# A change to a kernel

A Trainium2 kernel in raw Bass. Each change is traced through the code before it is run; then its result is given, and at the end why.

## The inputs

From the reference program:

~~~python
kernel_name = 'mk_macaron_d2_jaxref_r8_be6ae6'
~~~

The reference program's inputs, by name, type and shape:

~~~text
L0_attn_x: float32 [16, 512, 128]
L0_attn_WQ: float32 [128, 128]
L0_attn_WK: float32 [128, 128]
L0_attn_WV: float32 [128, 128]
L0_ffn_Wg: float32 [128, 8]
L0_ffn_bg: float32 [8]
L0_ffn_W1: float32 [8, 128, 512]
L0_ffn_b1: float32 [8, 512]
L0_ffn_W2: float32 [8, 512, 128]
L0_ffn_b2: float32 [8, 128]
L1_attn_W_in: float32 [512, 128]
L1_attn_conv_w1: float32 [256, 4]
L1_attn_conv_b1: float32 [256]
L1_attn_conv_w2: float32 [256, 4]
L1_attn_conv_b2: float32 [256]
L1_attn_conv_gates: float32 [2]
L1_attn_W_x: float32 [96, 256]
L1_attn_W_dt: float32 [256, 64]
L1_attn_b_dt: float32 [256]
L1_attn_A_log: float32 [256, 16]
L1_attn_D_param: float32 [256]
L1_attn_W_out: float32 [128, 256]
L1_ffn_gate_w: float32 [128, 8]
L1_ffn_w1: float32 [8, 128, 512]
L1_ffn_b1: float32 [8, 512]
L1_ffn_w2: float32 [8, 512, 128]
L1_ffn_b2: float32 [8, 128]
L1_ffn_gamma: float32 [128]
L1_ffn_beta: float32 [128]
~~~

## The kernel

This version passes the check below. Parts that the changes do not touch are left out, as marked.

~~~python
import concourse.bass as bass
from concourse import mybir
from contextlib import ExitStack
F32 = mybir.dt.float32
BF16 = mybir.dt.bfloat16
I32 = mybir.dt.int32
U32 = mybir.dt.uint32
ALU = mybir.AluOpType
ACT = mybir.ActivationFunctionType
AX = mybir.AxisListType
P = 128
BATCH, SEQ, D = 16, 512, 128
TOKENS = BATCH * SEQ
TILES = TOKENS // P
SEQ_TILES = SEQ // P
EXPERTS, TOPK, HIDDEN = 8, 2, 512
FT = HIDDEN // P
BLOCK = 256
BANK = 512
RING = 4
CAPACITY = -(-12 * TOKENS * TOPK // (10 * EXPERTS))
NBLK = TOKENS * TOPK // BLOCK + EXPERTS
REGION = 2 * TOKENS + BLOCK
DUMP = EXPERTS * REGION
ROW = D + 1 + TOPK
NOWHERE = TOPK * TOKENS
SPREAD = BLOCK // P
SIGN = EXPERTS
BASE = SIGN + TOPK * EXPERTS
MIDDLE = BASE + TOPK * EXPERTS
EIGHT = MIDDLE + EXPERTS
NUMBER = EIGHT + EXPERTS
SMALL = NUMBER + NBLK
PACK = HIDDEN + FT * D + FT
EPS = 1e-5
NEG = -1e30
SCALE = D ** -0.5
INNER, STATES, RANK, TAPS = 256, 16, 64, 4
DT = INNER // P
PAD = 2 * (TAPS - 1)
class Chain:
    def __init__(self, eng, sem):
        self.eng, self.sem, self.n, self.base = eng, sem, 0, None
    def turn(self, i, per, turns):
        self.base, self.start, self.per, self.turns = i * per, self.n, per, turns
    def leave(self):
        assert self.n - self.start == self.per, (self.n - self.start, self.per)
        self.n = self.start + self.per * self.turns
        self.base = None
    def link(self, ins):
        ins.then_inc(self.sem, 1)
        self.n += 1
        at = self.n
        yield
        self.eng.wait_ge(self.sem, at if self.base is None else self.base + at)
    def __call__(self, ins):
        straight(self.link(ins))
def straight(*parts):
    for part in parts:
        for _ in part:
            pass
def then(*parts):
    for part in parts:
        yield from part
def weave(*parts):
    parts = list(parts)
    while parts:
        for part in list(parts):
# ... lines 69 to 85 left out
class Stage:
    def __init__(self, nc, name):
        self.nc, self.name, self.ctx, self.sems = nc, name, ExitStack(), []
    def sem(self, n):
        self.sems.append(self.nc.alloc_semaphore(f"{self.name}_{n}"))
        return self.sems[-1]
    def sb(self, n, shape, dtype=F32):
        return self.ctx.enter_context(self.nc.sbuf_tensor(f"{self.name}_{n}", shape, dtype))
# ... lines 94 to 107 left out
def sequences(eng, body, chain=None, links=0, steps=BATCH, tail=1):
    turns = (steps - 3 - tail) // 2
    for s in range(3):
        body(s, s % 2, s // 2, s == 0, False)
    with eng.Fori(0, turns) as i:
        if chain is not None:
            chain.turn(i, links, turns)
        body(i * 2 + 3, 1, i + 1, False, False)
        body(i * 2 + 4, 0, i + 2, False, False)
        if chain is not None:
            chain.leave()
    for s in range(steps - tail, steps):
        body(s, s % 2, s // 2, False, s == steps - 1)
class Norm:
    def __init__(self, st, k, name, double=False, tiles=SEQ_TILES, cut=None):
        self.k, self.w, self.cut = k, 2 if double else 1, cut or (lambda s: (s * tiles, tiles))
        self.asked, self.logged, self.rooted, self.begun = (st.sem(f"{name}_{n}") for n in ("asked", "logged", "rooted", "begun"))
        self.stats = st.sb(f"{name}_stats", [P, tiles, 6])
        self.scaled = st.sem(f"{name}_scaled")
        self.mean, self.odd, self.var, self.shift, self.back = (st.sb(f"{name}_{n}", [P, tiles]) for n in ("mean", "odd", "var", "shift", "back"))
        self.shifted, self.root, self.newton, self.rstd = (st.sb(f"{name}_{n}", [P, self.w, tiles]) for n in ("shifted", "root", "newton", "rstd"))
    def dve_stats(self, nc, chain, s):
        chain.eng.sem_inc(self.begun, 1)
# ... lines 131 to 134 left out
        yield from chain.link(last)
        nc.vector.tensor_tensor(m, st[:, :, 1], st[:, :, 4], ALU.add)
        nc.vector.tensor_tensor(v, st[:, :, 2], st[:, :, 5], ALU.add)
        yield from chain.link(nc.vector.tensor_tensor(o, st[:, :, 1], st[:, :, 4], ALU.subtract))
        nc.vector.tensor_scalar(m, m, 0.5, None, ALU.mult)
        yield from chain.link(nc.vector.scalar_tensor_tensor(out=o, in0=o, scalar=0.25, in1=o, op0=ALU.mult, op1=ALU.mult))
        yield from chain.link(nc.vector.scalar_tensor_tensor(out=v, in0=v, scalar=1.0 / D, in1=o, op0=ALU.mult, op1=ALU.add))
# ... lines 142 to 145 left out
    def act_root(self, nc, act, s):
# ... lines 147 to 150 left out
        nc.scalar.activation(self.root[:, :, 0:T], self.root[:, :, 0:T], ACT.Exp, scale=-0.5).then_inc(self.rooted, 1)
    def dve_finish(self, nc, dve, chain, s):
# ... lines 153 to 155 left out
        yield from chain.link(nc.vector.scalar_tensor_tensor(out=newton, in0=root, scalar=-0.5, in1=root, op0=ALU.mult, op1=ALU.mult))
        yield from chain.link(nc.vector.tensor_tensor(newton, newton, shifted, ALU.mult))
        yield from chain.link(nc.vector.scalar_tensor_tensor(out=rstd, in0=newton, scalar=1.5, in1=root, op0=ALU.add, op1=ALU.mult))
# ... lines 159 to 161 left out
    def act_apply(self, nc, act, out, s):
        t0, T = self.cut(s)
        act.wait_ge(self.scaled, s + 1)
        for j in range(T):
            last = nc.scalar.activation(out[:, j, 0:D], rows_of(self.k.X, t0 + j), ACT.Identity, bias=self.shift[:, j:j + 1], scale=self.rstd[:, self.w - 1, j:j + 1])
        return last
class Router:
    def __init__(self, st, k, first, psT, psL, psP, sizes=None):
# ... lines 170 to 174 left out
        self.normed, self.flipped, self.turned, self.scored, self.centred = map(st.sem, ("r_normed", "r_flipped", "r_turned", "r_scored", "r_centred"))
        self.exped, self.chosen, self.placed, self.rowed, self.taken = map(st.sem, ("r_exped", "r_chosen", "r_placed", "r_rowed", "r_taken"))
        self.scattered = [st.sem(f"r_scattered{i}") for i in range(1 if self.whole else 2)]
        self.zeroed, self.tabled, self.counted = st.sem("r_zeroed"), st.sem("r_tabled"), st.sem("r_counted")
        self.xn = st.sb("r_xn", places + [ROW])
        self.xnT = st.sb("r_xnT", [P, T * P])
        self.L, self.prob, self.work = (st.sb(f"r_{n}", [P, T, EXPERTS]) for n in ("L", "prob", "work"))
        self.top, self.inv = st.sb("r_top", [P, T]), st.sb("r_inv", [P, T])
# ... lines 183 to 189 left out
    def cut(self, s):
        return (sum(self.sizes[:s]), self.sizes[s]) if self.whole else (s * self.tiles, self.tiles)
# ... lines 192 to 202 left out
    def dve_0(self, nc, dve, chain, s, b, turn):
        k, n = self.k, self.norm
        t0, T = self.cut(s)
        yield from n.dve_finish(nc, dve, chain, s)
        last = n.dve_scales(nc, s)
        if not self.first:
            yield from chain.link(nc.vector.scalar_tensor_tensor(out=n.back[:, 0:T], in0=n.mean[:, 0:T], scalar=-0.5, in1=n.rstd[:, 0, 0:T], op0=ALU.mult, op1=ALU.mult))
# ... lines 210 to 220 left out
    def act_back(self, nc, act, s):
        n = self.norm
        t0, T = self.cut(s)
        for j in range(T):
            x = rows_of(self.k.X, t0 + j)
            nc.scalar.activation(x, x, ACT.Identity, bias=n.back[:, j:j + 1], scale=n.rstd[:, 0, j:j + 1])
# ... lines 227 to 232 left out
    def pe_1b(self, nc, pe, s, b):
# ... lines 234 to 237 left out
        last.then_inc(self.scored, 1)
    def act_1(self, nc, act, s, b):
        n = self.cut(s)[1] * P
        act.wait_ge(self.flipped, s + 1)
        if self.first:
            nc.scalar.activation(self.xnT[:, 0:n], self.psT(b)[:, 0:n], ACT.Copy).then_inc(self.turned, 1)
        else:
            nc.scalar.activation(self.xnT[:, 0:n], self.psT(b)[:, 0:n], ACT.Identity, scale=self.k.gamma[:, :], bias=self.k.beta[:, :]).then_inc(self.turned, 1)
# ... lines 246 to 249 left out
    def dve_2a(self, nc, dve, chain, s, b):
        T = self.cut(s)[1]
        L, top, src = self.L[:, 0:T, :], self.top[:, 0:T], self.psL(b)[:, 0:T * EXPERTS].rearrange("p (t e) -> p t e", t=T)
        dve.wait_ge(self.scored, s + 1)
        if self.first:
            yield from chain.link(nc.vector.tensor_tensor(L, src, self.k.bg[:, :].rearrange("p (a e) -> p a e", a=1).to_broadcast([P, T, EXPERTS]), ALU.add))
            src = L
        yield from chain.link(nc.vector.tensor_reduce(top, src, AX.X, ALU.max))
        nc.vector.tensor_tensor(L, src, self.wide(top, T), ALU.subtract).then_inc(self.centred, 1)
    def act_2(self, nc, act, s):
        T = self.cut(s)[1]
        act.wait_ge(self.centred, s + 1)
        nc.scalar.activation(self.prob[:, 0:T, :], self.L[:, 0:T, :], ACT.Exp).then_inc(self.exped, 1)
    def dve_2b(self, nc, dve, chain, s, b):
        T = self.cut(s)[1]
        k, prob, work, hot, top, inv = self.k, self.prob[:, 0:T, :], self.work[:, 0:T, :], self.hot[:, 0:T, :], self.top[:, 0:T], self.inv[:, 0:T]
        rank = k.small[:, 0:EXPERTS].rearrange("p (a e) -> p a e", a=1).to_broadcast([P, T, EXPERTS])
        dve.wait_ge(self.exped, s + 1)
        for c in range(TOPK):
            h, pv = hot[:, :, c * EXPERTS:(c + 1) * EXPERTS], self.pv[:, c, 0:T]
            yield from chain.link(nc.vector.tensor_reduce(pv, prob, AX.X, ALU.max))
            yield from chain.link(nc.vector.tensor_tensor(work, prob, self.wide(pv, T), ALU.is_equal))
            yield from chain.link(nc.vector.tensor_tensor(work, work, rank, ALU.mult))
            yield from chain.link(nc.vector.tensor_reduce(top, work, AX.X, ALU.max))
            yield from chain.link(nc.vector.tensor_tensor(h, work, self.wide(top, T), ALU.is_equal))
            if c == 0:
                yield from chain.link(nc.vector.scalar_tensor_tensor(out=prob, in0=h, scalar=-4.0, in1=prob, op0=ALU.mult, op1=ALU.add))
        nc.vector.tensor_tensor(self.hot_bf[:, 0:T, :], hot, self.all4(k.small[:, SIGN:SIGN + TOPK * EXPERTS], T), ALU.mult).then_inc(self.chosen, 1)
        yield from chain.link(nc.vector.tensor_tensor(inv, self.pv[:, 0, 0:T], self.pv[:, 1, 0:T], ALU.add))
        yield from chain.link(nc.vector.reciprocal(inv, inv))
# ... lines 280 to 290 left out
    def dve_2c(self, nc, dve, chain, s, b):
# ... lines 292 to 294 left out
        yield from chain.link(nc.vector.tensor_tensor(pos, psP[:, 0:T * W].rearrange("p (t c) -> p t c", t=T), self.all4(self.run[:, :], T), ALU.add))
        nc.vector.tensor_tensor(self.run[:, :], psP[:, T * W:(T + 1) * W], self.run[:, :], ALU.add).then_inc(self.counted, 1)
        yield from chain.link(nc.vector.tensor_tensor(pos, pos, self.hot[:, 0:T, :], ALU.mult))
        yield from chain.link(nc.vector.tensor_reduce(row, pos.rearrange("p t (c e) -> p t c e", c=TOPK), AX.X, ALU.add))
# ... lines 299 to 301 left out
    def links(self):
        return (3, 2, 11 + 2, 3) if self.first else (3 + 1, 1, 11 + 2, 3)
# ... lines 304 to 308 left out
    def pool_one(self, pool, s, b, i):
        if i == 0:
            pool.wait_ge(self.rowed, s + 1)
            pool.sem_inc(self.taken, 1)
        pool.indirect_dma_start(out=self.k.xslots[:, :], out_offset=bass.IndirectOffsetOnAxis(ap=self.ids(s, b)[:, i:i + 1].bitcast(U32), axis=0),
                                in_=self.rows(s, b)[:, i // 2, :], in_offset=None, bounds_check=self.last_row, oob_is_err=False).then_inc(self.scattered[0 if self.whole else b], 16)
    def dve_tables(self, nc, dve, chain, st):
        k, E = self.k, EXPERTS
        names = "n1 start length nblk end before ones".split()
        n1, start, length, nblk, end, before, ones = (st.sb(f"r_{n}", [P, E]) for n in names)
        count_i = st.sb("r_count_i", [P, E], I32)
        owner, late = (st.sb(f"r_{n}", [P, NBLK, E]) for n in ("owner", "late"))
        of_block, row_f = st.sb("r_of_block", [P, NBLK]), st.sb("r_row_f", [P, NBLK])
        middle = k.small[:, MIDDLE:MIDDLE + E]
        per_block = lambda v: v.rearrange("p (a e) -> p a e", a=1).to_broadcast([P, NBLK, E])
        number = k.small[:, NUMBER:NUMBER + NBLK]
        numbers = number.rearrange("p (n a) -> p n a", a=1).to_broadcast([P, NBLK, E])
        counts = st.sb("r_counts", [P, TOPK * E])
        first_n, second_n = counts[:, 0:E], counts[:, E:2 * E]
        chain(nc.vector.tensor_tensor(counts[:, :], self.run[:, :], k.small[:, BASE:BASE + TOPK * E], ALU.subtract))
        chain(nc.vector.tensor_tensor(counts[:, :], counts[:, :], k.small[:, SIGN:SIGN + TOPK * E], ALU.mult))
# ... lines 330 to 360 left out
        chain(nc.vector.tensor_tensor(late[:, :, :], owner[:, :, :], per_block(k.small[:, EIGHT:EIGHT + E]), ALU.mult))
# ... lines 362 to 369 left out
    def sp_pads(self, nc, sp, empty, cleared):
        sp.wait_ge(self.tabled, 1)
        sp.wait_ge(cleared, 1)
# ... lines 373 to 375 left out
        for r in at:
            sp.dma_start(self.k.xslots[bass.ds(r, BLOCK), :].rearrange("(p r) d -> p (r d)", p=P), empty).then_inc(self.zeroed, 16)
# ... lines 378 to 380 left out
def clear_rows(nc, rows):
    rows = rows.rearrange("p (r d) -> p r d", d=ROW)
# ... lines 383 to 385 left out
class Take:
    def __init__(self, st, k, source, tiles=SEQ_TILES, cut=None):
        self.k, self.source, self.cut = k, source, cut or (lambda s: (s * tiles, tiles))
        self.arrived = [st.sem(f"t_arrived{i}") for i in range(2)]
        self.taken, self.summed = st.sem("t_taken"), st.sem("t_summed")
# ... lines 391 to 397 left out
    def pe(self, nc, pe, s, b, turn, out):
# ... lines 399 to 405 left out
        last.then_inc(self.summed, 1)
    def dve_sum(self, nc, dve, s, total):
        t0, T = self.cut(s)
        x = self.k.X[:, bass.ds(t0, T), :]
        dve.wait_ge(self.summed, s + 1)
        nc.vector.tensor_tensor(x, x, total[:, 0:T * D].rearrange("p (a d) -> p a d", a=T), ALU.add).then_inc(self.taken, 1)
        dve.wait_ge(self.taken, s + 1)
    def dve(self, nc, dve, chain, s, b, turn):
# ... lines 414 to 416 left out
        for c in range(TOPK):
            yield from chain.link(nc.vector.tensor_tensor(x, x, self.store[:, b, 0:T, c * D:(c + 1) * D], ALU.add))
        dve.sem_inc(self.taken, 1)
STEPS = [SEQ_TILES, SEQ_TILES] + [2 * SEQ_TILES] * (TILES // SEQ_TILES // 2 - 1)
def route_stage(nc, k, name, source, first, x=None, here=(), blank=(), w=None):
    with Stage(nc, name) as st:
        st.sems.extend(here)
        psT, psL, psP = st.pb("psT", [P, 2 * SEQ_TILES * P]), st.pb("psL", [P, 2, BANK]), st.pb("psP", [P, BANK])
        R = Router(st, k, first, lambda b: psT[:, :], lambda b: psL[:, b % 2, :], lambda b: psP[:, :], STEPS)
        G = Take(st, k, source, max(STEPS), R.cut) if source is not None else None
        psG = st.pb("psG", [P, 2 * SEQ_TILES * D]) if G else None
        empty = st.sb("empty", [P, SPREAD * ROW])
        blanked, linked, cleared, loaded, gated, exped = map(st.sem, ("blanked", "linked", "cleared", "loaded", "gated", "exped"))
# ... lines 430 to 436 left out
        def _(dve):
# ... lines 438 to 440 left out
            clear_rows(nc, empty[:, :]).then_inc(cleared, 1)
# ... lines 442 to 459 left out
            if w:
# ... lines 461 to 468 left out
                dve.wait_ge(exped, 2)
# ... lines 470 to 476 left out
        def _(act):
# ... lines 478 to 487 left out
            if w:
                act.wait_ge(loaded, 7 * 16)
                nc.scalar.activation(k.A[:, :, :], k.col[:, :, 4:], ACT.Exp).then_inc(exped, 1)
                act.wait_ge(gated, 1)
                nc.scalar.activation(k.gates[:, :], k.gates[:, :], ACT.Exp).then_inc(exped, 1)
# ... lines 493 to 513 left out
        def _(sp):
# ... lines 515 to 521 left out
            if blank:
                sp.wait_ge(cleared, 1)
# ... lines 524 to 529 left out
            R.sp_pads(nc, sp, empty[:, :], cleared)
            if blank:
                sp.wait_ge(blanked, 16 * len(blank))
def end_stage(nc, k, source, out):
    with Stage(nc, "end") as st:
        G = Take(st, k, source)
        linked, added, saved = st.sem("linked"), st.sem("added"), st.sem("saved")
        block = st.block()
        @block.vector
        def _(dve):
            chain = Chain(dve, linked)
            def one(s, b, turn, first, last):
                straight(G.dve(nc, dve, chain, s, b, turn))
                dve.sem_inc(added, 1)
            sequences(dve, one, chain, 2 * TOPK)
# ... lines 545 to 549 left out
        def _(act):
            for s in range(BATCH):
                act.wait_ge(added, s + 1)
                act.dma_start(out[s * SEQ:(s + 1) * SEQ, :].rearrange("(t p) d -> p t d", p=P), k.X[:, s * 4:s * 4 + 4, :]).then_inc(saved, 16)
            act.wait_ge(saved, BATCH * 16)
def load_rows(eng, k, x, here, s):
    t0, T = sum(STEPS[:s]), STEPS[s]
    eng.dma_start(k.X[:, t0:t0 + T, :], x[t0 * P:(t0 + T) * P, :].rearrange("(t p) d -> p t d", p=P)).then_inc(here[s], 16)
def load_stage(nc, k, x, here, consts, l0_bg, gate_w, gamma, beta):
    with Stage(nc, "load") as st:
        loaded, zeroed, cleared = map(st.sem, ("loaded", "zeroed", "cleared"))
        empty = st.sb("empty", [P, SPREAD * ROW])
        token_i, slot_i = st.sb("token_i", [P, TILES], I32), st.sb("slot_i", [P, SPREAD], I32)
        raw = st.sb("raw", [P, 3 * P])
        counted = st.sem("counted")
        block = st.block()
        @block.gpsimd
        def _(pool):
            nc.gpsimd.iota(token_i[:, :], pattern=[[TOPK * P, TILES]], base=0, channel_multiplier=TOPK)
            nc.gpsimd.iota(slot_i[:, :], pattern=[[1, SPREAD]], base=0, channel_multiplier=SPREAD).then_inc(counted, 1)
        @block.sync
        def _(sp):
            wide = lambda v: v.rearrange("(a e) -> a e", a=1)
            for dst, src in ((raw[:, :], consts[:, P:4 * P]), (k.ident[:, :], consts[:, 0:P]), (k.small[:, :], consts[:, 36 * P:]),
# ... lines 574 to 580 left out
        def _(act):
            act.wait_ge(cleared, 1)
            act.dma_start(k.xslots[DUMP:DUMP + BLOCK, :].rearrange("(p r) d -> p (r d)", p=P), empty[:, :]).then_inc(zeroed, 16)
            act.wait_ge(zeroed, 16)
        @block.vector
        def _(dve):
            nc.vector.memset(k.ones[:, :], 1.0)
            clear_rows(nc, empty[:, :]).then_inc(cleared, 1)
# ... lines 589 to 595 left out
def blocks_stage(nc, k, name, pack, down_bias, gelu, target, affine=False):
    with Stage(nc, name) as st:
        sem, sb, pb = st.sem, st.sb, st.pb
        w_ready = [sem(f"w_ready{i}") for i in range(RING)]
        x_ready = [sem(f"x_ready{i}") for i in range(RING)]
        stored = [sem(f"stored{i}") for i in range(RING)]
        x_flipped, xT_ready, h_summed, h_ready, y_summed, y_biased, y_ready, weighed, g_ready, sent = map(
            sem, ("x_flipped", "xT_ready", "h_summed", "h_ready", "y_summed", "y_biased", "y_ready", "weighed", "g_ready", "sent"))
        W = sb("W", [P, RING, PACK])
        b2 = sb("b2", [P, RING, 1, D])
        xs = sb("xs", [P, RING, SPREAD, ROW])
        to_row = sb("to_row", [P, RING, SPREAD], I32)
        first_g, gate = sb("first_g", [P, 2, SPREAD]), sb("gate", [P, 2, SPREAD])
        xT = sb("xT", [P, 2, BLOCK])
        H = sb("H", [P, 2, FT, BLOCK])
        yr = sb("yr", [P, RING, SPREAD, D])
# ... lines 612 to 644 left out
        def _(pool):
            last_row = pool.to_reg(NOWHERE - 1)
            def one(j, q, t):
                pool.wait_ge(y_ready, j + 1)
                pool.sem_inc(sent, 1)
                for s in range(SPREAD):
# ... lines 651 to 653 left out
            for q in range(RING):
                pool.wait_ge(stored[q], TURNS * SPREAD * 16)
        @block.tensor
        def _(pe):
            def flip_in(j, q, t):
                pe.wait_ge(x_ready[q], t * 16 + 16)
                for s in range(SPREAD):
                    last = nc.tensor.transpose(psX[:, s * P:(s + 1) * P], xs[:, q, s, 0:D], k.ident[:, :])
                last.then_inc(x_flipped, 1)
            def one(j, q, t):
# ... lines 664 to 672 left out
                for f in range(FT):
                    pe.wait_ge(h_ready, j * FT + f + 1)
                    for s in range(SPREAD):
                        last = nc.tensor.matmul(psY[:, b, s * D:(s + 1) * D], H[:, b, f, s * P:(s + 1) * P], W[:, q, HIDDEN + f * D:HIDDEN + (f + 1) * D],
                                                start=(f == 0 and s == 0), stop=(f == FT - 1 and s == SPREAD - 1))
# ... lines 678 to 681 left out
        def _(act):
            with act.Fori(0, TURNS) as t:
                for q in range(RING):
                    b = q % 2
                    for f in range(FT):
                        act.wait_ge(h_summed, (t * RING + q) * FT + f + 1)
                        nc.scalar.activation(H[:, b, f, :], psH[:, f, 0:BLOCK], gelu, bias=W[:, q, HIDDEN + FT * D + f:HIDDEN + FT * D + f + 1]).then_inc(h_ready, 1)
        @block.vector
        def _(dve):
# ... lines 691 to 695 left out
                else:
                    nc.vector.tensor_copy(xT[:, b, :], rows).then_inc(xT_ready, 1)
            def meant(j, q, t):
                if not (isinstance(t, int) and t == 0):
                    dve.wait_ge(stored[q], t * SPREAD * 16)
                b, middle = q % 2, k.middle[:, bass.ds(j, 1)]
                nc.vector.scalar_tensor_tensor(out=to_row[:, q, :], in0=k.slot[:, :], scalar=middle, in1=xs[:, q, :, D], op0=ALU.is_ge, op1=ALU.add)
                nc.vector.scalar_tensor_tensor(out=first_g[:, b, :], in0=k.slot[:, :], scalar=middle, in1=xs[:, q, :, D + 1], op0=ALU.is_lt, op1=ALU.mult)
                nc.vector.scalar_tensor_tensor(out=gate[:, b, :], in0=k.slot[:, :], scalar=middle, in1=xs[:, q, :, D + 2], op0=ALU.is_ge, op1=ALU.mult).then_inc(weighed, 1)
                dve.wait_ge(weighed, j + 1)
                nc.vector.tensor_tensor(gate[:, b, :], gate[:, b, :], first_g[:, b, :], ALU.add).then_inc(g_ready, 1)
            def one(j, q, t):
                b = q % 2
                if not final(j):
                    turn_in(j + 1, (q + 1) % RING)
                dve.wait_ge(y_summed, j + 1)
                nc.vector.tensor_tensor(yr[:, q, :, :], psY[:, b, 0:SPREAD * D].rearrange("p (s d) -> p s d", s=SPREAD), b2[:, q, :, :].to_broadcast([P, SPREAD, D]), ALU.add).then_inc(y_biased, 1)
                dve.wait_ge(y_biased, j + 1)
                dve.wait_ge(g_ready, j + 1)
                nc.vector.tensor_tensor(yr[:, q, :, :], yr[:, q, :, :], gate[:, b, :].rearrange("p (s a) -> p s a", a=1).to_broadcast([P, SPREAD, D]), ALU.mult).then_inc(y_ready, 1)
                if not final(j):
                    meant(j + 1, (q + 1) % RING, t + (q + 1) // RING)
            turn_in(0, 0)
            meant(0, 0, 0)
            turns(dve, one)
def attention_stage(nc, k, wqkv, source):
    with Stage(nc, "att") as st:
# ... lines 723 to 730 stand in the diff
        QT, KT = sb("QT", [P, 2, SEQ]), sb("KT", [P, 2, SEQ])
# ... lines 732 to 738 stand in the diff
        psR = pb("psR", [P, SEQ])
        G = Take(st, k, source)
        N = Norm(st, k, "n")
        R = Router(st, k, True, lambda b: psT[:, :], lambda b: psR[:, 0:4 * EXPERTS], lambda b: psR[:, 256:])
        block = st.block()
        ST = SEQ_TILES
        @block.sync
        def _(sp):
            sp.dma_start(W[:, :, :], wqkv).then_inc(w_ready, 16)
            for s in range(BATCH):
                G.load(sp, s)
            R.sp_pads(nc, sp, empty[:, :], cleared)
        there = lambda s, d: not isinstance(s, int) or 0 <= s + d < BATCH
        positive = lambda count: not isinstance(count, int) or count > 0
        @block.gpsimd
        def _(pool):
            R.pool_start(pool)
            def body(s, b, turn, first, last):
                if there(s, -2):
                    R.pool(pool, s - 2, b)
            sequences(pool, body, tail=3)
            R.pool(pool, BATCH - 2, 0)
            R.pool(pool, BATCH - 1, 1)
        @block.tensor
        def _(pe):
            pe.wait_ge(w_ready, 16)
            def project_a(s):
                pe.wait_ge(normed, s + 1)
                if positive(s):
                    pe.wait_ge(qk_ready, s * 2)
                for j in range(ST):
                    ins = nc.tensor.transpose(psT[:, j * P:(j + 1) * P], xn[:, j, :], k.ident[:, :])
                ins.then_inc(flipped, 1)
            def project_qk(s):
                pe.wait_ge(turned, s + 1)
                if positive(s):
                    pe.wait_ge(v_ready, s)
                nc.tensor.matmul(psQ[:, :], W[:, 0, :], xnT[:, :], start=True, stop=True).then_inc(q_summed, 1)
                nc.tensor.matmul(psT[:, :], W[:, 1, :], xnT[:, :], start=True, stop=True).then_inc(k_summed, 1)
            def project_v(s):
                pe.wait_ge(qk_ready, s * 2 + 1)
                for j in range(ST):
                    ins = nc.tensor.matmul(psQ[:, j * P:(j + 1) * P], xnT[:, j * P:(j + 1) * P], W[:, 2, :], start=True, stop=True)
                ins.then_inc(v_summed, 1)
            def scores(s, b, i):
                t, h, n = s * ST + i, i % 2, (i + 1) * P
                if i == 0:
                    pe.wait_ge(qk_ready, s * 2 + 2)
                if positive(t - 1):
                    pe.wait_ge(topped, t - 1)
                if i > 0:
                    nc.tensor.matmul(psS[:, h, 0:i * P], QT[:, b, i * P:n], KT[:, b, 0:i * P], start=True, stop=True)
                nc.tensor.matmul(psS[:, h, i * P:n], QT[:, b, i * P:n], KT[:, b, i * P:n], start=True, stop=False)
                nc.tensor.matmul(psS[:, h, i * P:n], k.ident_bf[:, :], k.causal[:, :], start=False, stop=True).then_inc(scored, 1)
            def flip_p(s, i):
                pe.wait_ge(exped, s * ST + i + 1)
                for j in range(i + 1):
                    ins = nc.tensor.transpose(psE[:, i % 2, j * P:(j + 1) * P], E[:, i % 2, j * P:(j + 1) * P], k.ident[:, :])
                ins.then_inc(p_flipped, 1)
            def weigh(s, b, i):
                t = s * ST + i
                pe.wait_ge(p_turned, t + 1)
                if i == 0:
                    pe.wait_ge(v_ready, s + 1)
                if positive(t):
                    pe.wait_ge(added, t)
                for j in range(i + 1):
                    ins = nc.tensor.matmul(psO[:, :], PT[:, i % 2, j * P:(j + 1) * P], V[:, b, j, :], start=(j == 0), stop=(j == i))
                ins.then_inc(summed, 1)
            def body(s, b, turn, first, last):
                for i in range(ST):
                    if i + 1 < ST:
                        scores(s, b, i + 1)
                    elif there(s, 1):
# ... lines 813 to 815 left out
                    elif there(s, -1):
                        flip_p(s - 1, ST - 1)
                    if i >= 2:
                        weigh(s, b, i - 2)
                    elif there(s, -1):
                        weigh(s - 1, 1 - b, i + 2)
                    if i == 0 and there(s, -2):
                        if there(s, 1):
                            pe.wait_ge(turned, s + 2)
                        R.pe_1a(nc, pe, s - 2, b)
                    if i == 1:
                        if there(s, -2):
                            if positive(s - 2):
                                pe.wait_ge(R.rowed, s - 2)
                            R.pe_1b(nc, pe, s - 2, b)
                        if there(s, 1):
                            project_qk(s + 1)
                    if i == 2 and there(s, 1):
                        project_v(s + 1)
                    if i == 3:
                        if there(s, -2):
                            R.pe_2(nc, pe, s - 2, b)
                        if there(s, 2):
                            project_a(s + 2)
            project_a(0)
            project_qk(0)
            project_v(0)
            scores(0, 0, 0)
            project_a(1)
            sequences(pe, body, tail=3)
            s, b = BATCH - 1, 1
            flip_p(s, 3)
            R.pe_1a(nc, pe, s - 1, 0)
            pe.wait_ge(R.rowed, s - 1)
            R.pe_1b(nc, pe, s - 1, 0)
            weigh(s, b, 2)
            weigh(s, b, 3)
            R.pe_2(nc, pe, s - 1, 0)
            R.pe_1a(nc, pe, s, b)
            pe.wait_ge(R.rowed, s)
            R.pe_1b(nc, pe, s, b)
            R.pe_2(nc, pe, s, b)
        @block.scalar
        def _(act):
            act.preload_act_table_set("natural_log_exp_and_others")
            def normal(s):
                N.act_apply(nc, act, xn, s).then_inc(normed, 1)
            def turn_rows(s):
                act.wait_ge(flipped, s + 1)
# ... lines 865 to 876 stand in the diff
                if positive(t - 1):
                    act.wait_ge(summed, t - 1)
                nc.scalar.activation(PT[:, i % 2, 0:n], psE[:, i % 2, 0:n], ACT.Copy).then_inc(p_turned, 1)
            def body(s, b, turn, first, last):
                for i in range(ST):
# ... lines 882 to 887 stand in the diff
                    nc.scalar.activation(E[:, i % 2, 0:n], S[:, i % 2, 0:n], ACT.Exp, bias=ntop[:, i:i + 1], scale=SCALE,
                                         accum_out=total[:, i:i + 1]).then_inc(exped, 1)
                    if i > 0:
                        turn_p(s, i - 1)
                    elif there(s, -1):
                        turn_p(s - 1, ST - 1)
                    if i == 0:
                        if there(s, -2):
                            R.act_1(nc, act, s - 2, b)
                        if there(s, 2):
                            N.act_root(nc, act, s + 2)
                    if i == 1:
                        if there(s, 1):
                            project_qk(s + 1, 1 - b)
                        if there(s, -1):
                            R.norm.act_root(nc, act, s - 1)
                    if i == 2:
                        if there(s, 1):
                            project_v(s + 1, 1 - b)
                        if there(s, 2):
                            normal(s + 2)
                    if i == 3:
                        if there(s, 2):
                            turn_rows(s + 2)
                        if there(s, -1):
                            R.act_0(nc, act, s - 1, 1 - b, turn - 1 + b)
            N.act_root(nc, act, 0)
            normal(0)
            turn_rows(0)
            project_qk(0, 0)
            project_v(0, 0)
# ... lines 919 to 924 stand in the diff
            R.act_1(nc, act, s - 1, 0)
            R.act_2(nc, act, s - 1)
            R.norm.act_root(nc, act, s)
            R.act_0(nc, act, s, b, s // 2)
            R.act_1(nc, act, s, b)
            R.act_2(nc, act, s)
# ... lines 931 to 936 stand in the diff
                yield from G.dve(nc, dve, chain, s, b, turn)
                yield from N.dve_stats(nc, chain, s)
            def normalize(s):
                yield from N.dve_finish(nc, dve, chain, s)
# ... lines 941 to 952 stand in the diff
                t = s * ST + i
                dve.wait_ge(exped, t + 1)
                yield from chain.link(nc.vector.reciprocal(inv[:, i:i + 1], total[:, i:i + 1]))
                dve.wait_ge(summed, t + 1)
                nc.vector.scalar_tensor_tensor(out=rows_of(k.X, t), in0=psO[:, :], scalar=inv[:, i:i + 1], in1=rows_of(k.X, t),
                                               op0=ALU.mult, op1=ALU.add).then_inc(added, 1)
            def renormalize(s):
                dve.wait_ge(added, (s + 1) * ST)
                yield from R.norm.dve_stats(nc, chain, s)
            straight(stats(0, 0, 0), normalize(0), stats(1, 1, 0), normalize(1))
            def body(s, b, turn, first, last):
                before, ahead, older = there(s, -1), there(s, 2), there(s, -2)
                weave(then(mask(s, 0), finish(s - 1, 2) if before else ()), stats(s + 2, b, turn + 1) if ahead else iter(()))
                straight(mask(s, 1))
                if before:
                    straight(finish(s - 1, 3), renormalize(s - 1))
                if older:
                    straight(R.dve_2a(nc, dve, chain, s - 2, b))
# ... lines 971 to 977 stand in the diff
            weave(R.dve_2c(nc, dve, chain, s - 1, 0), R.dve_0(nc, dve, chain, s, b, s // 2))
            straight(R.dve_2a(nc, dve, chain, s, b), R.dve_2b(nc, dve, chain, s, b), R.dve_2c(nc, dve, chain, s, b))
            R.dve_tables(nc, dve, chain, st)
def scan_stage(nc, k, source):
    with Stage(nc, "ssm") as st:
        sem, sb, pb = st.sem, st.sb, st.pb
        Win, Wtap, Wx, Wdt, Wout, col, A, diag, mixer = k.Win, k.Wtap, k.Wx, k.Wdt, k.Wout, k.col, k.A, k.diag, k.mixer
        xn = sb("xn", [P, 4, D])
        hT = sb("hT", [P, PAD + SEQ])
        pre = sb("pre", [P, 2 * DT, SEQ])
        absv, soft = pre[:, 0:DT, :], pre[:, DT:, :]
        zs, xc, delta = (sb(n, [P, 2, DT, SEQ]) for n in ("zs", "xc", "delta"))
        low = sb("low", [RANK + 2 * STATES, SEQ])
        v, rest = sb("v", [P, DT, SEQ]), sb("rest", [P, DT, SEQ])
        RA, RH, RP = 4, 4, 4
        dA, H, HC = (sb(n, [P, r, DT, SEQ]) for n, r in (("dA", RA), ("H", RH), ("HC", RP)))
        ST, NB = SEQ_TILES, STATES
        SKIP = 10
        CHUNK, SLOTS = 2, 4
        CHUNKS = STATES // CHUNK
        BC = sb("BC", [P, SLOTS, 2, CHUNK, SEQ])
        empty = dA[:, 0, :, :].rearrange("p a t -> p (a t)")[:, 0:SPREAD * ROW]
        psA, psX, ux = pb("psA", [P, SEQ]), pb("psX", [P, DT, SEQ]), pb("ux", [P, DT, SEQ])
        psR, psY = pb("psR", [P, SEQ]), pb("psY", [P, DT, SEQ])
        bc_ready, rows_out = [sem(f"bc_ready{i}") for i in range(SLOTS)], sem("rows_out")
        G, N = Take(st, k, source), Norm(st, k, "n")
        R = Router(st, k, False, lambda b: psR[:, :], lambda b: psR[:, 0:4 * EXPERTS], lambda b: psR[:, 256:])
        linked, setup, normed, flipped, turned, fronted, emptied, z_fronted, z_done, silu_done, mixes, mixed = map(
            sem, "linked setup normed flipped turned fronted emptied z_fronted z_done silu_done mixes mixed".split())
        projected, low_ready, one_ready, dt_summed, v_half, v_ready, abs_ready, u_ready, l_ready, rest_ready, sized, delta_ready, ux_ready = map(
            sem, "projected low_ready one_ready dt_summed v_half v_ready abs_ready u_ready l_ready rest_ready sized delta_ready ux_ready".split())
        dA_ready, dBx_half, dBx_done, h_half, h_ready, hc_ready, y_summed, y_ready, out_summed, added, cleared = map(
            sem, "dA_ready dBx_half dBx_done h_half h_ready hc_ready y_summed y_ready out_summed added cleared".split())
        block = st.block()
        LAST = BATCH - 1
        there = lambda s: 0 <= s < BATCH
# ... lines 1014 to 1018 left out
        def _(sp):
# ... lines 1020 to 1034 left out
            R.sp_pads(nc, sp, empty, cleared)
        @block.tensor
        def _(pe):
# ... lines 1038 to 1043 left out
            def flip(s):
                pe.wait_ge(normed, s + 1)
                at_least(pe, v_ready, s)
                for j in range(ST):
# ... lines 1048 to 1067 left out
            def mix(s):
                pe.wait_ge(silu_done, s + 1)
                pe.wait_ge(z_done, s * DT + DT)
                for dt, out in enumerate((psA, psR)):
                    if dt == 1:
                        pe.wait_ge(G.taken, min(s + 2, BATCH))
                        at_least(pe, added, s - 1)
# ... lines 1075 to 1088 left out
            def out(s):
                pe.wait_ge(y_ready, s + 1)
                pe.wait_ge(G.taken, min(s + 4, BATCH))
                for j in range(ST):
# ... lines 1093 to 1105 left out
            def logits(s):
                pe.wait_ge(added, s + 1)
# ... lines 1108 to 1110 left out
            def places(s):
                pe.wait_ge(added, min(s + 2, LAST))
# ... lines 1113 to 1128 left out
            for s in range(BATCH):
                b = s % 2
                before, after, later, older = there(s - 1), there(s + 1), there(s + 2), there(s - 2)
# ... lines 1132 to 1176 left out
        def _(act):
            def to_hT(s):
                act.wait_ge(flipped, s + 1)
                nc.scalar.activation(hT[:, PAD:], psA[:, :], ACT.Copy).then_inc(turned, 1)
            def empty(s, g, front):
                act.wait_ge(fronted, s * 4 + g + 1)
                at_least(act, sized, s)
                nc.scalar.activation(pre[:, g, :], front, ACT.Identity, bias=col[:, g % DT, g // DT:g // DT + 1]).then_inc(emptied, 1)
# ... lines 1185 to 1194 left out
            def to_xc(s, b):
                for dt, front in enumerate((psA, psR)):
                    act.wait_ge(mixes, s * DT + dt + 1)
                    nc.scalar.activation(xc[:, b, dt, :], front[:, :], ACT.Copy).then_inc(mixed, 1)
            def to_low(s):
                act.wait_ge(projected, s + 1)
                at_least(act, rows_out, s * 16)
                nc.scalar.activation(low[:, :], psA[0:RANK + 2 * STATES, :], ACT.Copy).then_inc(low_ready, 1)
            def soften(s):
                for dt in range(DT):
                    act.wait_ge(dt_summed, s * DT + dt + 1)
                    nc.scalar.activation(absv[:, dt, :], psA[:, :], ACT.Abs, bias=col[:, dt, 2:3]).then_inc(abs_ready, 1)
                    nc.scalar.activation(v[:, dt, :], psA[:, :], ACT.Relu, bias=col[:, dt, 2:3]).then_inc(v_half if dt == 0 else v_ready, 1)
                act.wait_ge(abs_ready, s * DT + DT)
                nc.scalar.activation(soft, absv, ACT.Exp, scale=-1.0).then_inc(u_ready, 1)
                act.wait_ge(u_ready, s + 1)
                nc.scalar.activation(rest[:, :, :], soft, ACT.Identity, bias=1.0).then_inc(one_ready, 1)
            def lengthen(s):
                act.preload_act_table_set("natural_log")
                act.wait_ge(u_ready, s + 1)
                nc.scalar.activation(absv, soft, ACT.Ln, bias=1.0).then_inc(l_ready, 1)
                act.preload_act_table_set("natural_log_exp_and_others")
            def decay(s, b, n):
# ... lines 1218 to 1220 left out
                for dt in range(DT):
                    last = nc.scalar.activation(dA[:, n % RA, dt, 1:], delta[:, b, dt, 1:], ACT.Exp, scale=A[:, dt, n:n + 1])
# ... lines 1223 to 1230 left out
            for g in range(4):
                empty(0, g, fronts[0][g])
# ... lines 1233 to 1240 left out
            empty(1, 0, psA[:, :])
            decay(0, 0, 0)
            empty(1, 1, psR[:, :])
            decay(0, 0, 1)
            decay(0, 0, 2)
            for s in range(BATCH):
                b = s % 2
                before, after, later, older = there(s - 1), there(s + 1), there(s + 2), there(s - 2)
                for n in range(NB):
                    if n + 3 < NB:
                        decay(s, b, n + 3)
                    elif after:
# ... lines 1253 to 1255 left out
                    if n == 2 and after:
                        empty(s + 1, 2, psA[:, :])
                    if n == 4 and later:
                        N.act_root(nc, act, s + 2)
                    if n == 4 and after:
                        empty(s + 1, 3, psA[:, :])
# ... lines 1262 to 1281 left out
                    if n == 12 and later:
                        to_hT(s + 2)
                        empty(s + 2, 0, psA[:, :])
                    if n == 13 and later:
                        empty(s + 2, 1, psR[:, :])
# ... lines 1287 to 1292 left out
        def _(pool):
            R.pool_start(pool)
            for s in range(BATCH):
                for n in range(NB):
# ... lines 1297 to 1301 left out
                    if n >= 8 and there(s - 2):
# ... lines 1303 to 1306 left out
        def _(dve):
# ... lines 1308 to 1311 left out
            def normalize(s):
                yield from N.dve_finish(nc, dve, chain, s)
# ... lines 1314 to 1332 left out
            def add(s):
                dve.wait_ge(out_summed, s + 1)
                four = k.X[:, bass.ds(s * ST, ST), :]
                nc.vector.tensor_tensor(four, four, psR[:, :].rearrange("p (a d) -> p a d", a=ST), ALU.add).then_inc(added, 1)
                dve.wait_ge(added, s + 1)
# ... lines 1338 to 1368 left out
            for s in range(BATCH):
                b = s % 2
                before, after, later, older = there(s - 1), there(s + 1), there(s + 2), there(s - 2)
# ... lines 1372 to 1401 left out
            clear_rows(nc, empty).then_inc(cleared, 1)
# ... lines 1403 to 1408 left out
def macaron_kernel(nc, x, consts, l0_pack, l1_pack, l0_b2, l1_b2, wqkv, l0_bg, l0_wg, l1_wg, gamma, beta, w_in, taps, w_x, w_dt, w_out, col, conv_gates, out):
    k = Core()
    with ExitStack() as ctx:
        sb = lambda n, s, t=F32: ctx.enter_context(nc.sbuf_tensor(n, s, t))
# ... lines 1413 to 1415 left out
        k.before = sb("before", [P, P], BF16)
# ... lines 1417 to 1422 left out
        k.token, k.slot = sb("token", [P, TILES]), sb("slot", [P, SPREAD])
# ... lines 1424 to 1427 left out
        k.Win, k.Wtap, k.diag = sb("Win", [P, 2 * INNER]), sb("Wtap", [P, 2, TAPS, INNER]), sb("diag", [P, DT, P])
        k.mixer = sb("mixer", [P, 2, P])
        k.Wx, k.Wdt, k.Wout = sb("Wx", [P, DT, RANK + 2 * STATES]), sb("Wdt", [RANK, INNER]), sb("Wout", [P, DT, D])
        k.col, k.gates, k.A = sb("col", [P, DT, 4 + STATES]), sb("gates", [P, 2]), sb("A", [P, DT, STATES])
        k.bc_rows = nc.dram_tensor("bc_rows", [2, 2 * STATES, SEQ], F32, kind="Internal").ap()
        k.xslots = nc.dram_tensor("xslots", [DUMP + BLOCK, ROW], F32, kind="Internal").ap()
        back = {n: nc.dram_tensor(f"{n}_back", [NOWHERE, D], F32, kind="Internal").ap() for n in "abcd"}
        here = [nc.alloc_semaphore(f"x_here{i}") for i in range(len(STEPS))]
        load_stage(nc, k, x, here, consts, l0_bg, (l0_wg, l1_wg), gamma, beta)
        route_stage(nc, k, "to_a", None, True, x, here, (back["a"], back["b"]),
                    {"in": w_in, "taps": taps, "x": w_x, "dt": w_dt, "out": w_out, "col": col, "gates": conv_gates})
        blocks_stage(nc, k, "a", l0_pack, l0_b2, ACT.Gelu_apprx_tanh, back["a"])
        attention_stage(nc, k, wqkv, back["a"])
        blocks_stage(nc, k, "b", l0_pack, l0_b2, ACT.Gelu_apprx_tanh, back["b"])
        route_stage(nc, k, "to_c", back["b"], False)
        blocks_stage(nc, k, "c", l1_pack, l1_b2, ACT.Gelu, back["c"], affine=True)
        scan_stage(nc, k, back["c"])
        blocks_stage(nc, k, "d", l1_pack, l1_b2, ACT.Gelu, back["d"], affine=True)
        end_stage(nc, k, back["d"], out)
def kernel(**inputs):
    import numpy as np
    import concourse.bacc as bacc
    from concourse.bass_utils import run_bass_kernel_spmd as run
    a = {n: np.asarray(v) for n, v in inputs.items()}
    def pack(w1, b1, w2):
        return np.concatenate([w1, w2.reshape(EXPERTS, FT, P, D).transpose(0, 2, 1, 3).reshape(EXPERTS, P, FT * D),
                               b1.reshape(EXPERTS, FT, P).transpose(0, 2, 1)], axis=2)
    r, c = np.arange(P)[:, None], np.arange(P)[None, :]
# ... lines 1456 to 1462 stand in the diff
    e = np.arange(EXPERTS)
    middle = e * REGION + TOKENS
    consts[:, 36 * P:] = np.concatenate([EXPERTS - e, np.repeat([-1, 1], EXPERTS), middle - 1, middle, middle, e, np.arange(NBLK)])
    two = lambda v: v.reshape(DT, P, -1).transpose(1, 0, 2)
    rows = lambda n: a[f"L1_attn_{n}"].reshape(INNER, -1)
    arrays = {
        "x": a["L0_attn_x"].reshape(TOKENS, D),
        "consts": consts,
        "l0_pack": pack(a["L0_ffn_W1"], a["L0_ffn_b1"], a["L0_ffn_W2"]),
        "l1_pack": pack(a["L1_ffn_w1"], a["L1_ffn_b1"], a["L1_ffn_w2"]),
        "l0_b2": a["L0_ffn_b2"], "l1_b2": a["L1_ffn_b2"],
        "wqkv": np.stack([a["L0_attn_WQ"].T, a["L0_attn_WK"].T, a["L0_attn_WV"].T], axis=1),
        "l0_bg": a["L0_ffn_bg"], "l0_wg": a["L0_ffn_Wg"], "l1_wg": a["L1_ffn_gate_w"],
        "gamma": a["L1_ffn_gamma"], "beta": a["L1_ffn_beta"],
        "w_in": a["L1_attn_W_in"].T,
        "taps": np.stack([a["L1_attn_conv_w1"].T, a["L1_attn_conv_w2"].T])[None],
        "w_x": two(a["L1_attn_W_x"].T), "w_dt": a["L1_attn_W_dt"].T, "w_out": two(a["L1_attn_W_out"].T),
        "col": two(np.concatenate([rows("conv_b1"), rows("conv_b2"), rows("b_dt"), rows("D_param"), rows("A_log")], axis=1)),
        "conv_gates": a["L1_attn_conv_gates"],
    }
    nc = bacc.Bacc("TRN2", target_bir_lowering=False, num_devices=1)
    given, args = {}, []
    for name, v in arrays.items():
        v = np.ascontiguousarray(v)
        given[f"in_{name}"] = v
        args.append(nc.dram_tensor(f"in_{name}", v.shape, mybir.dt.from_np(v.dtype), kind="ExternalInput").ap())
    args.append(nc.dram_tensor("out", (TOKENS, D), F32, kind="ExternalOutput").ap())
    macaron_kernel(nc, *args)
    return run(nc, [given], core_ids=[0]).results[0]["out"].reshape(BATCH, SEQ, D)
~~~

## The check

Each version is built for the chip and then run in the instruction-level simulator with its race detector on. The run must end, and the outputs must be finite and agree with the reference within bounds. A version can fail by a data race, a semaphore race, a deadlock, NaN or inf, wrong values, a read of memory that it has not written, or a refusal by the build. The simulator fills memory that was never written with NaN and refuses most reads of bytes that still belong to an earlier tile.

## Change 1, to the kernel above

~~~diff
--- before.py
+++ after.py
@@ -723,8 +723,8 @@
         sem, sb, pb = st.sem, st.sb, st.pb
         w_ready, linked, normed, flipped, turned, q_summed, k_summed, v_summed, qk_ready, v_ready = map(
             sem, ("w_ready", "linked", "normed", "flipped", "turned", "q_summed", "k_summed", "v_summed", "qk_ready", "v_ready"))
-        scored, topped, exped, p_flipped, p_turned, summed, added, holed, cleared = map(
-            sem, ("scored", "topped", "exped", "p_flipped", "p_turned", "summed", "added", "holed", "cleared"))
+        scored, topped, exped, distant, p_flipped, p_turned, summed, added, holed, cleared, large, begun = map(
+            sem, ("scored", "topped", "exped", "distant", "p_flipped", "p_turned", "summed", "added", "holed", "cleared", "large", "begun"))
         W = sb("W", [P, 3, P])
         xn = sb("xn", [P, 4, D])
         xnT = sb("xnT", [P, SEQ])
@@ -732,7 +732,7 @@
         V = sb("V", [P, 2, 4, D])
         hole, S, E, PT = (sb(n, [P, 2, SEQ]) for n in ("hole", "S", "E", "PT"))
         top, ntop, total, inv = (sb(n, [P, SEQ_TILES]) for n in ("top", "ntop", "total", "inv"))
-        empty = sb("empty", [P, SPREAD * ROW])
+        empty, big = sb("empty", [P, SPREAD * ROW]), sb("big", [P, 1])
         psT = pb("psT", [P, SEQ])
         psQ, psO = pb("psQ", [P, SEQ]), pb("psO", [P, D])
         psS, psE = pb("psS", [P, 2, SEQ]), pb("psE", [P, 2, SEQ])
@@ -865,12 +865,18 @@
                 nc.scalar.activation(xnT[:, :], psT[:, :], ACT.Copy).then_inc(turned, 1)
             def project_qk(s, b):
                 act.wait_ge(q_summed, s + 1)
-                nc.scalar.activation(QT[:, b, :], psQ[:, :], ACT.Copy).then_inc(qk_ready, 1)
+                nc.scalar.activation(QT[:, b, :], psQ[:, :], ACT.Copy, scale=-1.0).then_inc(qk_ready, 1)
                 act.wait_ge(k_summed, s + 1)
                 nc.scalar.activation(KT[:, b, :], psT[:, :], ACT.Copy).then_inc(qk_ready, 1)
             def project_v(s, b):
                 act.wait_ge(v_summed, s + 1)
                 nc.scalar.activation(V[:, b, :, :], psQ[:, :].rearrange("p (a d) -> p a d", a=4), ACT.Copy).then_inc(v_ready, 1)
+            def holes(s, i):
+                t, n, h = s * ST + i, (i + 1) * P, i % 2
+                act.wait_ge(scored, t + 1)
+                nc.scalar.activation(hole[:, h, 0:n], psS[:, h, 0:n], ACT.Abs, scale=1e36).then_inc(distant, 1)
+                act.wait_ge(distant, t + 1)
+                nc.scalar.activation(hole[:, h, 0:n], hole[:, h, 0:n], ACT.Relu, scale=NEG, bias=big[:, :]).then_inc(holed, 1)
             def turn_p(s, i):
                 t, n = s * ST + i, (i + 1) * P
                 act.wait_ge(p_flipped, t + 1)
@@ -882,6 +888,12 @@
                     t, n = s * ST + i, (i + 1) * P
                     if i == 2 and there(s, -2):
                         R.act_2(nc, act, s - 2)
+                    if positive(t):
+                        act.wait_ge(topped, t)
+                    if i + 1 < ST:
+                        holes(s, i + 1)
+                    elif there(s, 1):
+                        holes(s + 1, 0)
                     act.wait_ge(topped, t + 1)
                     if positive(t - 1):
                         act.wait_ge(p_flipped, t - 1)
@@ -919,6 +931,8 @@
             N.act_root(nc, act, 1)
             normal(1)
             turn_rows(1)
+            act.wait_ge(large, 1)
+            holes(0, 0)
             sequences(act, body, tail=3)
             s, b = BATCH - 1, 1
             turn_p(s, 3)
@@ -931,6 +945,7 @@
         @block.vector
         def _(dve):
             chain = Chain(dve, linked)
+            nc.vector.memset(big[:, :], -NEG).then_inc(large, 1)
             clear_rows(nc, empty[:, :]).then_inc(cleared, 1)
             chain(R.dve_start(nc))
             def stats(s, b, turn):
@@ -941,12 +956,11 @@
                 N.dve_scales(nc, s).then_inc(N.scaled, 1)
             def mask(s, i):
                 t, n, h = s * ST + i, (i + 1) * P, i % 2
-                dve.wait_ge(scored, t + 1)
-                yield from chain.link(nc.vector.tensor_scalar(hole[:, h, 0:n], psS[:, h, 0:n], 0.0, NEG, ALU.is_equal, ALU.mult))
+                dve.wait_ge(holed, t + 1)
                 if positive(t - 1):
                     dve.wait_ge(exped, t - 1)
-                dve.sem_inc(holed, 1)
-                chain(nc.vector.tensor_tensor_reduce(out=S[:, h, 0:n], in0=psS[:, h, 0:n], in1=hole[:, h, 0:n], scale=1.0, scalar=3.0 * NEG,
+                dve.sem_inc(begun, 1)
+                yield from chain.link(nc.vector.tensor_tensor_reduce(out=S[:, h, 0:n], in0=psS[:, h, 0:n], in1=hole[:, h, 0:n], scale=-1.0, scalar=3.0 * NEG,
                                                      op0=ALU.add, op1=ALU.max, accum_out=top[:, i:i + 1]))
                 nc.vector.tensor_scalar(ntop[:, i:i + 1], top[:, i:i + 1], -SCALE, None, ALU.mult).then_inc(topped, 1)
             def finish(s, i):
@@ -971,7 +985,7 @@
                 weave(then(mask(s, 2), finish(s, 0)), normalize(s + 2) if ahead else iter(()), R.dve_2b(nc, dve, chain, s - 2, b) if older else iter(()))
                 weave(then(mask(s, 3), finish(s, 1), R.dve_2c(nc, dve, chain, s - 2, b) if older else ()),
                       R.dve_0(nc, dve, chain, s - 1, 1 - b, turn - 1 + b) if before else iter(()))
-            sequences(dve, body, chain, 2 * (3 * ST + 2 + 4 + 3 + 4 + sum(R.links())), tail=3)
+            sequences(dve, body, chain, 2 * (2 * ST + 2 + 4 + 3 + 4 + sum(R.links())), tail=3)
             s, b = BATCH - 1, 1
             straight(finish(s, 2), R.dve_2a(nc, dve, chain, s - 1, 0), finish(s, 3))
             weave(R.dve_2b(nc, dve, chain, s - 1, 0), renormalize(s))
@@ -1456,7 +1470,7 @@
     consts = np.zeros((P, 36 * P + SMALL), np.float32)
     consts[:, 0:P] = r == c
     consts[:, P:2 * P] = r < c
-    consts[:, 2 * P:3 * P] = np.where(c > r, NEG, 0.0)
+    consts[:, 2 * P:3 * P] = np.where(c > r, -NEG, 0.0)
     consts[:, 3 * P:4 * P] = r == c
     for n in range(32):
         consts[:96, (4 + n) * P:(5 + n) * P] = (np.arange(96) % 32 == n)[:, None]
~~~

### Trace

1. The hunks in order.
- Semaphores `distant`, `large` and `begun` are added to the attention stage.
- `big` [P,1] is allocated in SBUF.
- `project_qk` evacuates Q with `scale=-1.0`.
- A new ACT routine `holes` reads `psS[:, h]` and writes `hole[:, h]` twice, incrementing `distant`, then `holed`.
- The ACT body gains a `topped` wait and a call to `holes` one tile ahead.
- The ACT prologue gains a wait on `large` and `holes(0, 0)`.
- DVE gains a memset of `big`.
- `mask` loses the `is_equal` instruction, waits on `holed`, increments `begun`, and uses `scale=-1.0`.
- The link count goes from 3*ST to 2*ST.
- The host's causal constant changes sign.

2. Names and space. `sem` prefixes the stage name, so `begun` becomes `att_begun`, while Norm's is made from `f"{name}_{n}"`. There is no clash. `big` adds 4 bytes of data per partition, too small to need a sum.

3. `big` before its first read. `nc.vector.memset(big[:, :], -NEG).then_inc(large, 1)` is DVE's first instruction. ACT runs `act.wait_ge(large, 1)` before `holes(0, 0)`, and every other `holes` follows on the same queue. The [P,1] fp32 bias has the form that `ntop[:, i:i + 1]` already takes.

4. Can `hole[:, h]` be overwritten while DVE reads it? At tile t, ACT waits `topped >= t`, then runs `holes` for t+1.
- Half (t+1)%2 was last read by `mask` of tile t-1, whose `topped` increment is number t. That increment sits on an instruction after `chain.link` has waited for the reduce.
- First trips: t=0 skips the wait and writes half 1, which is fresh; `holes(0, 0)` wrote half 0.
- Middle, s=5 i=3 (t=23): the wait is 23, and `holes(6, 0)` has t=24, half 0, last read by tile 22, whose increment is number 23.
- Last: s=15 i=3 calls nothing, so 64 tiles get 64 `holes`.

The buffer is safe.

5. PSUM. `psS` [P,2,SEQ] gives each half 512 fp32, one bank. PE rewrites half h for tile t after `pe.wait_ge(topped, t - 1)`, so tile t-2 has passed DVE. That DVE step waited `holed >= t-1`, so ACT's read finished too. Could ACT and DVE read one bank together? DVE reads the bank for tile t only after `holed >= t+1`, which fires on the Relu, after the Abs was waited for through `distant`. ACT's next read there needs `scored` for t+2, which needs `topped` of tile t. No two engines share a bank at once.

6. ACT reading its own output: `act.wait_ge(distant, t + 1)` stands between Abs and the in-place Relu. `distant` and `holed` have ACT as sole incrementer; `begun` is DVE's alone, and the printed code shows no wait on it. The old `dve.sem_inc(holed, 1)` has no printed waiter either, so moving `holed` to ACT leaves no stale count.

7. Deadlock: does ACT, running one tile ahead, close a cycle?
- Prologue: PE emits `scores(0, 0, 0)` before `project_a(1)`, needing `qk_ready` 2, which ACT produced in `project_qk(0, 0)`. `holes(0, 0)` then gets `scored` 1.
- s=0 i=0: `holes(0, 1)` needs `scored` 2, PE's first work in its body.
- s=5 i=1 (t=21): `holes(5, 2)` needs `topped` 21 (mask of tile 20, hole made at t=19) and `scored` 23. PE reaches `scores(5, b, 2)` after its i=0 trip, whose `weigh(4, ·, 2)` uses `p_turned` from ACT's i=3 trip of s=4.
- i=2: `R.act_2` precedes `holes(s, 3)`; DVE's `dve_2b` waits on it inside the weave with `mask(s, 2)`, and ACT's later `topped` wait comes afterwards.
- i=3: `holes(s + 1, 0)` needs PE `scores` of s+1, fed by `project_qk(s + 1)` at ACT's i=1 and, through PE's own order, by `project_v` on `qk_ready`, also from i=1.
- s=15: no extra `holes`.

Lines 813 to 815 and parts of the norm routines are left out. The printed waits all point backwards in ACT's order, so no cycle shows.

8. Link count. `mask` now has one link per tile (the reduce), where it had two. `finish` has one. Per sequence that is 2*ST, matching `2 * (2 * ST + ...)`. The assertion in `leave` holds.

9. Operand legality. Abs and Relu are filler in each activation set according to the Trainium skill's "ScalarE: Activation LUTs" page, for relu and abs by name, so the loaded set holds them. ScalarE may read PSUM. The reduce takes one PSUM and one SBUF tensor, within the limit of one PSUM input.

10. Signs. `psS` is now -qk, plus 1e30 where c > r. The reduce is intended to give -(psS + hole) = qk - hole, and -1e30 where masked. The maximum then works as before, provided that `scale` multiplies the sum before the maximum; the Trainium skill does not say. For s=0, the hole is Relu(0 + 1e30) = 1e30, hence S = -1e30, as before.

11. Range of the new intermediate. `ACT.Abs, scale=1e36` is applied to `psS[:, h, 0:n]`.
- For an ordinary score of 5 the result is 5e36, finite.
- n is (i+1)*P, so the diagonal block is included. There c > r holds 1e30, added by `k.ident_bf` times `k.causal`.
- 1e30 * 1e36 = 1e66, far over fp32's 3.4e38. The result is +inf, stored to `hole` in SBUF.
- Tile t=0, row 0, columns 1 to 127 already do this, whatever the inputs.

12. Does the inf reach an output? Relu computes -1e30 * inf + 1e30 = -inf, and Relu of -inf is 0. For ordinary scores, 5e36 * -1e30 also overflows inside the affine step to -inf and gives 0. No 0 * inf or inf - inf appears, because zero scores give 0 * -1e30. The final hole is finite, and so is S. The arithmetic would therefore finish with right values, but an inf is written to memory and read back by the Relu. The old form, `is_equal` times NEG, never left the finite range.

13. Weighing. Synchronisation, banks, link count and signs close. The remaining fault is certain on every schedule: inf in `hole` at the first masked tile. It is harmless to the final numbers, so the version passes only if non-finite values are examined in the outputs alone. The check names NaN or inf as a failure, so the forecast is a stop at the first Abs of a diagonal block, with a pass as the close alternative.

Verdict before the run: it produces NaN or inf (chance of passing: 42 in 100).

### Result

The version produced NaN or inf.

~~~text
NonfiniteError: dt.float32@att_psS_set:[[1024, 128], [1, 128]]_scaled_and_biased has 8128 nonfinite elements, 49.609375%
~~~

## Trying a fix

Step 11 found it: `att_psS` is read 128 by 128, the first Abs, and 8128 of 16384 is 128*127/2, the entries with c > r. Step 12's Relu overflows likewise. The repair must bound mask and bias so that one finite scale serves both.

~~~diff
--- before.py
+++ after.py
@@ -875,7 +875,7 @@
                 t, n, h = s * ST + i, (i + 1) * P, i % 2
                 act.wait_ge(scored, t + 1)
-                nc.scalar.activation(hole[:, h, 0:n], psS[:, h, 0:n], ACT.Abs, scale=1e36).then_inc(distant, 1)
+                nc.scalar.activation(hole[:, h, 0:n], psS[:, h, 0:n], ACT.Abs).then_inc(distant, 1)
                 act.wait_ge(distant, t + 1)
-                nc.scalar.activation(hole[:, h, 0:n], hole[:, h, 0:n], ACT.Relu, scale=NEG, bias=big[:, :]).then_inc(holed, 1)
+                nc.scalar.activation(hole[:, h, 0:n], hole[:, h, 0:n], ACT.Relu, scale=-1e29, bias=big[:, :]).then_inc(holed, 1)
             def turn_p(s, i):
                 t, n = s * ST + i, (i + 1) * P
@@ -946,5 +946,5 @@
         def _(dve):
             chain = Chain(dve, linked)
-            nc.vector.memset(big[:, :], -NEG).then_inc(large, 1)
+            nc.vector.memset(big[:, :], 2.0 ** 30).then_inc(large, 1)
             clear_rows(nc, empty[:, :]).then_inc(cleared, 1)
             chain(R.dve_start(nc))
@@ -1471,5 +1471,5 @@
     consts[:, 0:P] = r == c
     consts[:, P:2 * P] = r < c
-    consts[:, 2 * P:3 * P] = np.where(c > r, -NEG, 0.0)
+    consts[:, 2 * P:3 * P] = np.where(c > r, 2.0 ** 30, 0.0)
     consts[:, 3 * P:4 * P] = r == c
     for n in range(32):
~~~

A masked score is now about 1.07e9, so the Relu's input is about -1.07e38, within fp32. A zero score gives a hole of 2**30; any score above about 1.1e-20 in size gives 0. Times SCALE, -2**30 still drives Exp to 0. Counts and waits stay. Risks: a left-out use of the causal constant, the reduce's order of `scale` and maximum, and a deadlock or race that the early stop hid. A pass is likelier than not. Chance of passing: 80 in 100.

The patched version passed the check.

The pass confirms that the sizes were the fault: both products now stay finite, so the patch cures it without added order. It also bears out the reduce's order of `scale` and maximum; no hunk was tested alone, and the patched version was not run on a chip. The exact zero test stays given up, and the patch loosens it: change 1 left a hole for a nonzero score below 1e-36 in size, the patch for one below about 1.1e-20. A full hole is now 2**30, not 1e30.

## Why change 1 failed

The rule of the check is that the scaled and biased value inside an activation must be finite in fp32, not merely its output. ScalarE computes `func(scale * in + bias)`, as the Trainium skill's "ScalarE: Activation LUTs" page states, so the overflow comes before the function, whatever the function would return. Before the change, `ALU.is_equal` yielded 0 or 1 before `NEG` multiplied it.

Harm on a chip is not shown: that page gives infinities per-function results, and values would be right if Abs gave +inf and Relu 0 (not run).

The trace in hindsight. The forecast was right, and step 11 decided it. Steps 4 and 8 hold: 64 `holes` calls and 2*ST links. Steps 11 to 13 place the inf in `hole`; the message puts it one stage earlier, in the scaled value, so the store and the Relu's read were not reached. That settles step 13's doubt whether outputs alone are examined. Step 12 notes the Relu's overflow and finds the final values unharmed, but counts only the stored inf against the version; under the same rule the Relu's overflow is a second fault, and the patched version mends it. Step 10 left the place of `scale` open; the pass fits scaling before the maximum. Step 7 rested partly on left-out lines, and the pass shows no deadlock.

To carry over. When a mask test is moved into a ScalarE activation with a huge scale, multiply that scale by the largest value in the operand, mask constants included, and check that the scaled and biased value before the function is finite in fp32, in every activation of the chain.
